# A change to a kernel

A Trainium2 kernel in raw Bass. Each change is traced through the code before it is run; then its result is given, and at the end why.

## The inputs

From the reference program:

~~~python
kernel_name = 'mk_recurrent_d2_jaxref_r8_7e23df'
~~~

The reference program's inputs, by name, type and shape:

~~~text
L0_attn_x: float32 [2, 1024, 128]
L0_ffn_signatures_raw: float32 [64, 128]
L0_ffn_knot_values: float32 [8]
L0_ffn_temperature: float32 [1]
L0_ffn_compress_w1: float32 [128, 32]
L0_ffn_compress_b1: float32 [32]
L0_ffn_compress_w2: float32 [32, 2]
L0_ffn_compress_b2: float32 [2]
L0_ffn_spline_w1: float32 [64, 2, 16]
L0_ffn_spline_b1: float32 [64, 16]
L0_ffn_spline_w2: float32 [64, 16, 1]
L0_ffn_spline_b2: float32 [64, 1]
L0_ffn_directions: float32 [64, 128]
L0_ffn_norm_gamma: float32 [128]
L0_ffn_norm_beta: float32 [128]
L0_ffn_output_scale: float32 [1]
L1_attn_W_q: float32 [128, 128]
L1_attn_W_k: float32 [128, 128]
L1_attn_W_v: float32 [128, 128]
L1_attn_W_o: float32 [128, 128]
L1_attn_gn_weight: float32 [128]
L1_attn_gn_bias: float32 [128]
L1_ffn_gate_w: float32 [128, 8]
L1_ffn_gate_b: float32 [8]
L1_ffn_w1: float32 [8, 128, 512]
L1_ffn_b1: float32 [8, 512]
L1_ffn_w2: float32 [8, 512, 128]
L1_ffn_b2: float32 [8, 128]
~~~

## The kernel

This version passes the check below. Parts that the changes do not touch are left out, as marked.

~~~python
from contextlib import ExitStack
import concourse.bass as bass
from concourse import mybir
F32 = mybir.dt.float32
BF16 = mybir.dt.bfloat16
U32 = mybir.dt.uint32
ALU = mybir.AluOpType
ACT = mybir.ActivationFunctionType
AX = mybir.AxisListType
P = 128
D = 128
NB, SEQ = 2, 1024
N = NB * SEQ
NT = N // P
TB = SEQ // P
QT = 4
NQ = NT // QT
QW = QT * P
EPS = 1e-5
NTILES, TPC = 64, 8
NCL = NTILES // TPC
NKNOT = 8
COMP, GRID = 32, 16
NSC = NTILES + NCL
TW1, TB1, TW2, TB2, TDIR = 0, 2 * GRID, 3 * GRID, 4 * GRID, 4 * GRID + 1
TABW = TDIR + D
H, DH = 16, 8
C = 32
CT, CQ, CB = P // C, QW // C, SEQ // C
NG, GH = 4, 4
NE, CAP, F = 8, 80, 512
FT = F // P
SLOTS = NE * CAP
NOWHERE = 2 * N
CONST_COLS = {}
def _layout():
    at = 0
# ... lines 38 to 44 stand in the diff
CONST_W = _layout()
def kernel_program(nc, L0_attn_x, L0_ffn_signatures_raw, L0_ffn_knot_values, L0_ffn_temperature,
                   L0_ffn_compress_w1, L0_ffn_compress_b1, L0_ffn_compress_w2, L0_ffn_compress_b2,
                   L0_ffn_spline_w1, L0_ffn_spline_b1, L0_ffn_spline_w2, L0_ffn_spline_b2,
                   L0_ffn_directions, L0_ffn_norm_gamma, L0_ffn_norm_beta, L0_ffn_output_scale,
# ... lines 50 to 54 left out
    with ExitStack() as ctx:
        def sb(name, shape, dt=F32):
            return ctx.enter_context(nc.sbuf_tensor(name, shape, dt))
        def sem(name):
            return ctx.enter_context(nc.semaphore(name))
        bank = [ctx.enter_context(nc.psum_tensor(f"bank{i}", [P, 512], F32)) for i in range(8)]
        bank_filled = [sem(f"bank{i}_filled") for i in range(8)]
        bank_emptied = [sem(f"bank{i}_emptied") for i in range(8)]
        cst = sb("cst", [P, CONST_W])
        def K(name, parts=P):
            at, w = CONST_COLS[name]
            return cst[0:parts, at:at + w]
        x = sb("x", [P, NT, D])
        xn = sb("xn", [P, NT, D + 1])
        prob = sb("prob", [P, NT, D])
        xnT = sb("xnT", [P, N])
        pT = sb("pT", [P, N])
        ebuf = sb("ebuf", [P, 2, TB, QW])
        stats = sb("stats", [P, NT, 6])
        mv = sb("mv", [P, NT, 2])
        veps = sb("veps", [P, NT])
        rstd = sb("rstd", [P, NT])
        sumexp = sb("sumexp", [P, NT])
        rsum = sb("rsum", [P, NT])
        lse = sb("lse", [P, NT])
        nlse = sb("nlse", [P, NT])
        negent = sb("negent", [P, NT])
        nexp = sb("nexp", [P, NT])
        s0 = sb("s0", [P, NT, D + 1])
        ratio = sb("ratio", [P, NT])
# ... lines 85 to 90 left out
        temp = sb("temp", [P, 2])
        cw1 = sb("cw1", [P, COMP])
        cb1 = sb("cb1", [COMP, 1])
        cw2 = sb("cw2", [COMP, 2])
        cb2 = sb("cb2", [P, 2])
        hT_room = sb("hT_room", [P, N])
        hT = hT_room[0:COMP, :]
        comp = sb("comp", [P, NT, 2])
        table = sb("table", [NTILES, TABW])
        gamma = sb("gamma", [P, D])
        beta = sb("beta", [P, D])
        oscale = sb("oscale", [P, 1])
# ... lines 103 to 108 left out
        sel8 = sb("sel8", [P, NT, 8])
# ... lines 110 to 113 left out
        small = sb("small", [P, 6, NT * 8])
# ... lines 115 to 117 left out
        xn2 = sb("xn2", [P, NT, D])
        wT = sb("wT", [P, 4, P])
        wraw = xn2[:, 0:4, :]
# ... lines 121 to 128 left out
        gpt = sb("gpt", [P, 3, NT])
        idx_f = sb("idx_f", [CAP, NE, 6])
        idx_t = sb("idx_t", [CAP, 3, NE])
# ... lines 132 to 137 stand in the diff
        xn2T = xnT
        w1 = sb("w1", [P, NE, F])
        w2 = sb("w2", [P, NE, FT, D])
        kexp = pT[:, :].rearrange("p (c a) -> p c a", c=CQ)
        qexp = ebuf[:, 0].rearrange("p a b -> p (a b)")[:, NG * QW:2 * NG * QW].rearrange("p (c a) -> p c a", c=CQ)
        vexp = [hT_room[:, :].rearrange("p (c a) -> p c a", c=CQ),
                xn[:, :, :].rearrange("p a b -> p (a b)")[:, 0:N].rearrange("p (c a) -> p c a", c=CQ)]
        smask = ebuf[:, 0].rearrange("p a b -> p (a b)")[:, 0:NG * QW].rearrange("p (c g i) -> p c g i", c=CQ, g=NG)
# ... lines 146 to 151 left out
        def q_keep(q):
            return cal_a[:, :, :, :].rearrange("p a b c -> p (a b c)")[:, QW * (q % 2):QW * (q % 2) + QW]
        kd = y[:, 0:TB, :]
        vtok = sc[:, :, :].rearrange("p a b -> p (a b)")[:, 0:TB * D].rearrange("p (t d) -> p t d", t=TB)
        kvm = prob[:, 0:TB, :].rearrange("p a b -> p (a b)").rearrange("p (e c) -> p e c", e=C)
        state = prob[:, TB:NT, :].rearrange("p a b -> p (a b)").rearrange("p (e c) -> p e c", e=C)
        dtab = s0[:, :, :].rearrange("p a b -> p (a b)")[:, 0:C * CB]
        yT = oneT_room
        slot_mask = picked_room[:, :].bitcast(BF16).rearrange("p (t s) -> p t s", t=NT)
        g_tok = picked_room[:, 0:NT * D].rearrange("p (t d) -> p t d", t=NT)
        ident_in = sem("ident_in")
# ... lines 163 to 168 stand in the diff
        dve_step = sem("dve_step")
        pool_step = sem("pool_step")
        var_ready = sem("var_ready")
        rstd_ready = sem("rstd_ready")
        xn_ready = sem("xn_ready")
        exp_ready = sem("exp_ready")
        lse_ready = sem("lse_ready")
        nlse_ready = sem("nlse_ready")
        p_ready = sem("p_ready")
        negent_ready = sem("negent_ready")
# ... lines 179 to 184 left out
        cal_in = sem("cal_in")
        cal_exp = sem("cal_exp")
# ... lines 187 to 189 left out
        silu_ready = sem("silu_ready")
        x2_ready = sem("x2_ready")
        xn2_ready = sem("xn2_ready")
        rows_stored = sem("rows_stored")
# ... lines 194 to 209 left out
        g_in = [sem(f"g_in{q}") for q in range(NQ)]
# ... lines 211 to 215 left out
        quarters = range(NQ)
        turns = {
            0: ["sigT", "xnT0", "xnT2", "oneT0", "oneT2", "xn2T0", "xn2T2", "b1T", "QT0", "vrep0.1", "vrep0.3", "QT1", "vrep1.1", "vrep1.3",
# ... lines 219 to 228 stand in the diff
        last = {2: ["s2_2"], 3: ["s2_3"], 4: ["gn1"], 5: ["gd1"]}
        for i in range(NG):
# ... lines 231 to 237 stand in the diff
        def psum(name):
            return bank[turn[name][0]]
        def free(pe, name):
            b, n = turn[name]
            assert in_order[b].pop(0) == name, name
            if n:
                pe.wait_ge(bank_emptied[b], n)
            return bank[b]
        def filled(eng, name):
            b, n = turn[name]
            eng.wait_ge(bank_filled[b], n + 1)
            return bank[b]
        def moved(eng, name):
            b, n = turn[name]
            eng.wait_ge(bank_emptied[b], n + 1)
        block = ctx.enter_context(nc.Block())
        def bc(ap, shape):
            return ap.to_broadcast(shape)
        @block.sync
        def _(sp):
            i0, iw = CONST_COLS["ident"]
            xr = L0_attn_x.rearrange("b (t p) d -> p (b t) d", p=P)
            for q in range(NQ):
                sp.dma_start(x[:, QT * q:QT * q + QT, :], xr[:, QT * q:QT * q + QT, :]).then_inc(x_in[q], 16)
# ... lines 262 to 267 stand in the diff
            sp.dma_start(gnw[:, 1:2], L1_attn_gn_bias.unsqueeze(1)).then_inc(w_in, 16)
            sp.dma_start(gate_w[:, :], L1_ffn_gate_w).then_inc(w_in, 16)
            sp.dma_start(gate_b[:, :], L1_ffn_gate_b.partition_broadcast(P)).then_inc(w_in, 16)
            sp.dma_start(b1raw[:, :], L1_ffn_b1.rearrange("e (f p) -> (e f) p", p=P)).then_inc(w_in, 16)
            sp.dma_start(b2r[:, :, :], L1_ffn_b2.partition_broadcast(CAP)).then_inc(moe_in, 16)
            sp.dma_start(w1[:, :, :], L1_ffn_w1.rearrange("e d f -> d e f")).then_inc(moe_in, 16)
            sp.dma_start(w2[:, :, :, :], L1_ffn_w2.rearrange("e (f p) d -> p e f d", p=P)).then_inc(moe_in, 16)
# ... lines 275 to 283 stand in the diff
            for q in range(NQ):
                sp.dma_start(g_tok[:, QT * q:QT * q + QT, :], growv[:, QT * q:QT * q + QT, :]).then_inc(g_in[q], 16)
            outr = out_rows.rearrange("(t p) d -> p t d", p=P)
# ... lines 287 to 293 stand in the diff
        def _(pool):
            n_step = [0]
            def link(ins):
                n_step[0] += 1
                ins.then_inc(pool_step, 1)
                pool.wait_ge(pool_step, n_step[0])
            uses = [0]
            def inv_sqrt(out_ap, var_ap, n, parts=P):
# ... lines 302 to 312 stand in the diff
            for b in range(NB):
                ts = slice(TB * b, TB * b + TB)
                inv_sqrt(rstd[:, ts], mv[:, ts, 1], TB)
                pool.wait_ge(yhat_ready, b + 1)
# ... lines 317 to 332 stand in the diff
            inv_sqrt(gns[:, 0, 6:7], gns[:, 0, 5:6], 1)
            pool.wait_ge(silu2_ready, 1)
            pool.wait_ge(zeros_stored, 16)
# ... lines 336 to 338 left out
            inv_sqrt(gns[:, 1, 6:7], gns[:, 1, 5:6], 1)
        @block.scalar
        def _(act):
# ... lines 342 to 358 stand in the diff
                act.wait_ge(xn_ready, q + 2)
                act.activation(prob[:, ts, :], xn[:, ts, 0:D], ACT.Exp).then_inc(exp_ready, 1)
                filled(act, f"xnT{q}")
                act.activation(xnT[:, QW * q:QW * q + QW], psum(f"xnT{q}")[:, :], ACT.Copy).then_inc(bank_emptied[turn[f"xnT{q}"][0]], 1)
            for q in range(NQ):
                filled(act, f"sc{q}")
                act.activation(sc[:, QT * q:QT * q + QT, :], psum(f"sc{q}")[:, :].rearrange("p (a b) -> p a b", a=QT)[:, :, 0:NSC],
                               ACT.Copy).then_inc(bank_emptied[turn[f"sc{q}"][0]], 1)
            act.wait_ge(temp_ready, 1)
            moved(act, "sc3")
            act.activation(small[:, 0, :].rearrange("p (a b) -> p a b", b=8), sc[:, :, NTILES:NSC], ACT.Exp,
                           scale=temp[:, 1:2]).then_inc(cal_exp, 1)
            act.wait_ge(p_ready, NQ)
            act.activation(lse[:, :], sumexp[:, :], ACT.Ln).then_inc(lse_ready, 1)
# ... lines 373 to 381 stand in the diff
                    filled(act, f"A{QT * (half - 1) - 1}")
                for j in range(TB):
                    filled(act, f"S{b}.{h}.{j}")
                    act.activation(ebuf[:, half % 2, j, :], psum(f"S{b}.{h}.{j}")[:, :], ACT.Exp,
                                   bias=nlse[:, TB * b + j:TB * b + j + 1]).then_inc(bank_emptied[2 + j % 2], 1)
            def attention_copy(h):
                for i in range(QT):
                    t = QT * h + i
                    filled(act, f"A{t}")
                    act.activation(s0[:, t, :], psum(f"A{t}")[:, 0:D + 1], ACT.Copy).then_inc(bank_emptied[4 + t % 2], 1)
            def ffn_silu(b):
                act.wait_ge(yaff_ready, b + 1)
# ... lines 394 to 411 stand in the diff
            for i in range(8):
# ... lines 413 to 425 stand in the diff
                act.activation(xn2T[:, QW * q:QW * q + QW], psum(f"xn2T{q}")[:, :], ACT.Copy).then_inc(bank_emptied[turn[f"xn2T{q}"][0]], 1)
            def output_copy(q):
                filled(act, f"y{q}")
                act.activation(yT[:, QW * q:QW * q + QW], psum(f"y{q}")[:, :], ACT.Copy).then_inc(bank_emptied[7], 1)
            def value_copies(b):
                for k in range(2):
                    q = 2 * b + k
                    filled(act, f"vtok{q}")
                    act.activation(vtok[:, QT * k:QT * k + QT, :], psum(f"vtok{q}")[:, :].rearrange("p (a b) -> p a b", a=QT),
                                   ACT.Copy).then_inc(bank_emptied[turn[f"vtok{q}"][0]], 1)
            def spread(q):
                filled(act, f"KT{q}")
                if q:
                    filled(act, f"R{q - 1}.{NG - 1}")
                for m in range(GH):
                    ins = act.activation(kexp[:, :, C * m:C * m + C], psum(f"KT{q}")[:, :].rearrange("p (c j) -> p c j", c=CQ),
                                         ACT.Copy, scale=K("mask_k")[:, m:m + 1])
                ins.then_inc(bank_emptied[1], 1)
# ... lines 444 to 458 left out
            act.activation(b1T[:, :], psum("b1T")[:, 0:NE * FT], ACT.Copy).then_inc(bank_emptied[0], 1)
            act.wait_ge(lg_ready, 1)
            act.activation(small[:, 1, :], small[:, 0, :], ACT.Exp).then_inc(lgexp_ready, 1)
# ... lines 462 to 478 left out
        def _(pe):
            idt = K("ident")
            pe.wait_ge(ident_in, 16)
            def done(ins, name):
                ins.then_inc(bank_filled[turn[name][0]], 1)
# ... lines 484 to 497 left out
            for q in range(NQ):
                pe.wait_ge(xn_ready, q + 2)
                transposes(f"xnT{q}", [xn[:, QT * q + i, 0:D] for i in range(QT)])
                if q == 1:
                    pe.wait_ge(sigT_ready, 1)
# ... lines 503 to 509 stand in the diff
                ob = free(pe, f"h0_{q}")
                done(pe.matmul(ob[0:COMP, :], cw1[:, :], xnT[:, QW * q:QW * q + QW], start=True, stop=True), f"h0_{q}")
            def components():
                ob = free(pe, "comp")
                for t in range(NT):
                    if t % QT == 0:
                        moved(pe, f"h0_{t // QT}")
                    ins = pe.matmul(ob[:, 2 * t:2 * t + 2], hT[:, P * t:P * t + P], cw2[:, :], start=True, stop=True)
                done(ins, "comp")
            def scores(b, h):
                for j in range(TB):
                    name = f"S{b}.{h}.{j}"
                    ob = free(pe, name)
                    t = TB * b + j
                    done(pe.matmul(ob[:, :], xnT[:, P * t:P * t + P], pT[:, SEQ * b + QW * h:SEQ * b + QW * h + QW],
                                   start=True, stop=True), name)
            def values(b, h):
                half = 2 * b + h
                for i in range(QT):
                    t = QT * half + i
                    ob = free(pe, f"A{t}")
                    for j in range(TB):
                        if i == 0:
                            moved(pe, f"S{b}.{h}.{j}")
                        ins = pe.matmul(ob[:, 0:D + 1], ebuf[:, half % 2, j, P * i:P * i + P], xn[:, TB * b + j, :],
                                        start=(j == 0), stop=(j == TB - 1))
                    done(ins, f"A{t}")
            def pick_rows():
                pe.wait_ge(onehot_ready, 1)
                for q in range(NQ):
                    transposes(f"oneT{q}", [onehot[:, QT * q + i, :] for i in range(QT)])
                for i in range(NT // 2):
                    name = f"pick{i}"
                    ob = free(pe, name)
                    moved(pe, f"oneT{2 * i // QT}")
                    for k in range(2):
# ... lines 546 to 571 stand in the diff
                for t in range(TB * b, TB * b + TB):
                    if t % QT == 0:
                        moved(pe, f"xn2T{t // QT}")
                    ins = pe.matmul(ob[:, NE * t:NE * t + NE], xn2T[:, P * t:P * t + P], gate_w[:, :], start=True, stop=True)
                if b == NB - 1:
# ... lines 577 to 588 left out
            def chunk_products(b):
                for k in range(2):
                    moved(pe, f"ktok{2 * b + k}")
                    moved(pe, f"vtok{2 * b + k}")
                for c in range(CT):
                    ob = free(pe, f"KV{b}.{c}")
                    rows = slice(C * c, C * c + C)
                    for t in range(TB):
                        for g in range(NG):
                            cols = slice(C * g, C * g + C)
                            ins = pe.matmul(ob[cols, C * t:C * t + C], kd[rows, t, cols], vtok[rows, t, cols],
                                            start=True, stop=True, tile_position=(C * c, C * g))
                    done(ins, f"KV{b}.{c}")
# ... lines 602 to 676 left out
            def expert_out(e):
                name = f"eo{e // 2}"
                ob = free(pe, name) if e % 2 == 0 else psum(name)
# ... lines 680 to 689 left out
                    t = QT * q + i
                    ins = pe.matmul(ob[:, P * i:P * i + P], yT[:, P * t:P * t + P], wT[:, 3, :], start=True, stop=True)
                done(ins, f"s2_{q}")
# ... lines 693 to 701 stand in the diff
            chunk_scores(0)
            chunk_inputs(1)
            chunk_outputs(0)
# ... lines 705 to 707 left out
            chunk_products(1)
# ... lines 709 to 734 left out
        def _(dve):
            n_step = [0]
            def link(ins):
                n_step[0] += 1
                ins.then_inc(dve_step, 1)
                dve.wait_ge(dve_step, n_step[0])
# ... lines 741 to 745 left out
            def tile_stats(src, ts):
                for t in ts:
                    ins = dve.bn_stats(stats[:, t, :], src[:, t, 0:D])
                link(ins)
                for t in ts:
                    ins = dve.bn_aggr(mv[:, t, :], stats[:, t, :])
                return variances(ins)
            def normalize(q):
                dve.wait_ge(rstd_ready, q + 1)
# ... lines 755 to 773 left out
            dve.tensor_copy(sigT[:, 0:NTILES], psum("sigT")[:, 0:NTILES]).then_inc(bank_emptied[0], 1)
# ... lines 775 to 777 left out
            dve.scalar_tensor_tensor(out=sigT[:, NTILES:NSC], in0=clsum[:, 0:NCL], scalar=0.0, in1=clsum[:, NCL:2 * NCL],
                                     op0=ALU.is_gt, op1=ALU.subtract).then_inc(sigT_ready, 1)
# ... lines 780 to 783 left out
            link(dve.tensor_scalar(temp[:, 0:1], temp[:, 0:1], 1e-6, None, ALU.add))
            link(dve.reciprocal(temp[:, 1:2], temp[:, 0:1]))
            dve.tensor_scalar(temp[:, 1:2], temp[:, 1:2], -1.0, None, ALU.mult).then_inc(temp_ready, 1)
            link(dve.tensor_tensor(dknots[:, 0:7], knots[:, 1:8], knots[:, 0:7], ALU.subtract))
            for q in quarters:
                ts = slice(QT * q, QT * q + QT)
                dve.wait_ge(exp_ready, q + 1)
                link(dve.tensor_reduce(sumexp[:, ts], prob[:, ts, :], AX.X, ALU.add))
                link(dve.reciprocal(rsum[:, ts], sumexp[:, ts]))
                dve.tensor_tensor(prob[:, ts, :], prob[:, ts, :], bc(rsum[:, ts].unsqueeze(2), [P, QT, D]), ALU.mult).then_inc(p_ready, 1)
            W = NT * 8
            rows = lambda i: small[:, i, :]
# ... lines 796 to 801 stand in the diff
                ge = cal_a[:, :, :, :].rearrange("p t a b -> p (t a) b")
                hot = cal_b[:, :, :, :].rearrange("p t a b -> p (t a) b")
                part = cal_a[:, :, :, :].rearrange("p t a b -> p (t a) b")[:, :, 0:7]
                link(dve.tensor_tensor(ge, bc(rows(1).unsqueeze(2), [P, W, 8]), bc(K("thr").unsqueeze(1), [P, W, 8]), ALU.is_ge))
                link(dve.tensor_tensor(hot, ge[:, :, 0:7], ge[:, :, 1:8], ALU.subtract))
                link(dve.tensor_reduce(rows(2), ge[:, :, 1:7], AX.X, ALU.add))
                link(dve.tensor_tensor(rows(1), rows(1), rows(2), ALU.subtract))
                link(dve.tensor_tensor(part, hot, bc(dknots[:, 0:7].unsqueeze(1), [P, W, 7]), ALU.mult))
                link(dve.tensor_reduce(rows(2), part, AX.X, ALU.add))
                link(dve.tensor_tensor(part, hot, bc(knots[:, 0:7].unsqueeze(1), [P, W, 7]), ALU.mult))
                link(dve.tensor_reduce(rows(3), part, AX.X, ALU.add))
                link(dve.tensor_tensor(rows(1), rows(1), rows(2), ALU.mult))
                link(dve.tensor_tensor(gate8[:, :, :].rearrange("p a b -> p (a b)"), rows(1), rows(3), ALU.add))
            def first_max(out8, values):
# ... lines 816 to 819 left out
                return dve.tensor_tensor(out8, r3(4), bc(row16[:, 0, :].unsqueeze(2), [P, NT, 8]), ALU.is_equal)
            calibrate(0)
            link(first_max(ohc[:, :, :], gate8[:, :, :]))
            link(dve.tensor_tensor(cal_a[:, :, :, :], sc[:, :, 0:NTILES].rearrange("p t (c l) -> p t c l", c=NCL),
                                   bc(ohc[:, :, :].unsqueeze(3), [P, NT, NCL, TPC]), ALU.mult))
            dve.tensor_reduce(sel8[:, :, :], cal_a[:, :, :, :].rearrange("p t c l -> p t l c"), AX.X, ALU.add).then_inc(cal_in, 1)
            calibrate(1)
            link(first_max(ohl[:, :, :], gate8[:, :, :]))
            dve.tensor_tensor(onehot[:, :, :].rearrange("p t (c l) -> p t c l", c=NCL),
                              bc(ohc[:, :, :].unsqueeze(3), [P, NT, NCL, TPC]),
                              bc(ohl[:, :, :].unsqueeze(2), [P, NT, NCL, TPC]), ALU.mult).then_inc(onehot_ready, 1)
            filled(dve, "comp")
            dve.tensor_tensor(comp[:, :, :], psum("comp")[:, 0:2 * NT].rearrange("p (a b) -> p a b", b=2),
                              bc(cb2[:, :].unsqueeze(1), [P, NT, 2]), ALU.add).then_inc(bank_emptied[6], 1)
# ... lines 834 to 845 stand in the diff
            col = lambda at: picked[:, :, at:at + GRID]
            dve.tensor_tensor(spl[:, 0], col(TW1), bc(comp[:, :, 0:1], [P, NT, GRID]), ALU.mult)
            link(dve.tensor_tensor(spl[:, 1], col(TW1 + GRID), bc(comp[:, :, 1:2], [P, NT, GRID]), ALU.mult))
            link(dve.tensor_tensor(spl[:, 0], spl[:, 0], spl[:, 1], ALU.add))
            link(dve.tensor_tensor(spl[:, 0], spl[:, 0], col(TB1), ALU.add))
            link(dve.scalar_tensor_tensor(out=spl[:, 1], in0=spl[:, 0], scalar=0.0, in1=col(TW2), op0=ALU.max, op1=ALU.mult))
# ... lines 852 to 858 stand in the diff
                    ins = dve.scalar_tensor_tensor(out=y[:, t, :], in0=picked[:, t, TDIR:TABW], scalar=row16[:, 1, t:t + 1],
                                                   in1=xn[:, t, 0:D], op0=ALU.mult, op1=ALU.add)
                link(ins)
                n = tile_stats(y, tr)
                dve.wait_ge(rstd_ready, n)
# ... lines 864 to 893 stand in the diff
            dve.tensor_tensor(r3(2), psum("lg")[:, 0:W].rearrange("p (a b) -> p a b", b=NE),
                              bc(gate_b[:, :].unsqueeze(1), [P, NT, NE]), ALU.add).then_inc(bank_emptied[6], 1)
            moved(dve, "lg")
            link(dve.tensor_reduce(row16[:, 2, :], r3(2), AX.X, ALU.max))
            dve.tensor_tensor(r3(0), r3(2), bc(row16[:, 2, :].unsqueeze(2), [P, NT, NE]), ALU.subtract).then_inc(lg_ready, 1)
            dve.wait_ge(lg_ready, 1)
            first_max(ohc[:, :, :], r3(0)).then_inc(exp_mask_ready, 1)
            def chunk_products(b):
                for c in range(CT):
                    filled(dve, f"KV{b}.{c}")
                    dve.tensor_tensor(kvm.rearrange("p e (t c) -> p e t c", c=CT)[:, :, :, c],
                                      psum(f"KV{b}.{c}")[:, 0:C * TB].rearrange("p (t e) -> p e t", e=C),
                                      bc(K("mask_kv").unsqueeze(2), [P, C, TB]), ALU.mult).then_inc(bank_emptied[2 + c], 1)
            def chunk_states(b):
                for c in range(CT):
# ... lines 909 to 911 left out
                dve.tensor_tensor_scan(flat(state), dtab, flat(kvm), 0.0, ALU.mult, ALU.add).then_inc(state_ready, 1)
            def chunk_operands(q):
# ... lines 914 to 916 left out
                dve.tensor_tensor(q_keep(q).rearrange("p (c i) -> p c i", c=CQ), psum(f"QT{q}")[:, :].rearrange("p (c i) -> p c i", c=CQ),
                                  bc(K("decay_q").unsqueeze(1), [P, CQ, C]), ALU.mult).then_inc(bank_emptied[0], 1)
                moved(dve, f"QT{q}")
                for i in range(QT):
                    name = f"vrep{q}.{i}"
                    filled(dve, name)
                    dve.tensor_tensor(vexp[q % 2][:, CT * i:CT * i + CT, :], psum(name)[:, :].rearrange("p (c a) -> p c a", c=CT),
                                      bc(K("mask_v").unsqueeze(1), [P, CT, P]), ALU.mult).then_inc(bank_emptied[turn[name][0]], 1)
            def chunk_decays(q):
                if q:
                    filled(dve, f"y{q - 1}")
                for k in range(QT):
                    name = f"R{q}.{k}"
                    filled(dve, name)
                    dve.tensor_tensor(smask[:, CT * k:CT * k + CT, :, :].rearrange("p c g i -> p c (g i)"),
                                      psum(name)[:, :].rearrange("p (c a) -> p c a", c=CT),
                                      bc(K("decay_s").unsqueeze(1), [P, CT, P]), ALU.mult).then_inc(bank_emptied[2 + k], 1)
            def dispatch_positions():
                filled(dve, "tot")
                dve.tensor_copy(rows(3).rearrange("p (e t) -> p e t", e=NE),
                                psum("tot")[:, 0:W].rearrange("p (t e) -> p e t", e=NE)).then_inc(bank_emptied[7], 1)
                moved(dve, "tot")
                link(dve.tensor_tensor_scan(rows(4), K("reset"), rows(3), 0.0, ALU.mult, ALU.add))
                link(dve.tensor_tensor(rows(5), rows(4), rows(3), ALU.subtract))
                filled(dve, "cum")
                dve.tensor_tensor(r3(2), psum("cum")[:, 0:W].rearrange("p (t e) -> p t e", e=NE),
                                  rows(5).rearrange("p (e t) -> p t e", e=NE), ALU.add).then_inc(bank_emptied[6], 1)
# ... lines 944 to 951 left out
            def slot_masks():
                for t in range(NT):
                    dve.tensor_scalar(slot_mask[:, t, :], K("iota"), slotv[:, t:t + 1], None, ALU.is_equal).then_inc(slotmask_ready, 1)
# ... lines 955 to 957 left out
                dve.tensor_copy(info[:, :, 0:2], K("ids").rearrange("p (t k) -> p t k", k=2))
# ... lines 959 to 964 left out
            def slot_indices():
                filled(dve, "idx")
                dve.tensor_copy(idx_f[:, :, :], psum("idx")[0:CAP, 0:8 * NE].rearrange("p (e k) -> p e k", e=NE)[:, :, 0:6])\
                    .then_inc(bank_emptied[6], 1)
# ... lines 969 to 974 left out
                link(dve.tensor_tensor(idx_t[:, 2, :], idx_t[:, 1, :], K("oob", CAP), ALU.mult))
# ... lines 976 to 982 left out
            def norm_middle(b):
                gv = lambda a, w=1: gns[:, b, a:a + w]
                filled(dve, f"gn{b}")
                dve.tensor_copy(gv(2, 2), psum(f"gn{b}")[:, 0:2]).then_inc(bank_emptied[turn[f"gn{b}"][0]], 1)
                moved(dve, f"gn{b}")
                link(dve.tensor_tensor(gv(8), gv(0), gv(2), ALU.subtract))
                dve.tensor_tensor(gv(4), gv(8), gv(8), ALU.mult).then_inc(gn_dev, 1)
            def norm_end(b):
                gv = lambda a, w=1: gns[:, b, a:a + w]
                filled(dve, f"gd{b}")
                dve.tensor_tensor(gv(5), psum(f"gd{b}")[:, 0:1], gv(3), ALU.add).then_inc(bank_emptied[turn[f"gd{b}"][0]], 1)
                moved(dve, f"gd{b}")
                n = variances(dve.tensor_copy(gv(9), gv(5)))
                dve.wait_ge(rstd_ready, n)
# ... lines 997 to 1000 left out
            def gather_copies():
                for h in range(2):
                    filled(dve, f"xgT{h}")
                    dve.tensor_copy(xgT[:, 4 * h:4 * h + 4, :], psum(f"xgT{h}")[:, 0:4 * CAP].rearrange("p (e c) -> p e c", e=4))\
                        .then_inc(bank_emptied[turn[f"xgT{h}"][0]], 1)
            def hidden_sum(e):
                name = f"h{e}"
                filled(dve, name)
                dve.tensor_tensor(hb[:, e % 4], psum(name)[:, 0:FT * CAP].rearrange("p (f c) -> p f c", f=FT),
                                  bc(b1T[:, FT * e:FT * e + FT].unsqueeze(2), [P, FT, CAP]), ALU.add)\
                    .then_inc(bank_emptied[turn[name][0]], 1)
            def expert_sum(h):
                es = slice(2 * h, 2 * h + 2)
                filled(dve, f"eo{h}")
                dve.tensor_tensor(eo[:, es, :], psum(f"eo{h}")[0:CAP, 0:2 * D].rearrange("p (e d) -> p e d", e=2), b2r[:, es, :], ALU.add)\
                    .then_inc(bank_emptied[0], 1)
# ... lines 1017 to 1022 left out
            def finish(q):
                ts = slice(QT * q, QT * q + QT)
                filled(dve, f"s2_{q}")
                dve.wait_ge(g_in[q], 16)
                dve.tensor_tensor(g_tok[:, ts, :], psum(f"s2_{q}")[:, :].rearrange("p (a b) -> p a b", a=QT), g_tok[:, ts, :], ALU.mult)\
                    .then_inc(bank_emptied[turn[f"s2_{q}"][0]], 1)
                moved(dve, f"s2_{q}")
                dve.tensor_tensor(x[:, ts, :], x[:, ts, :], g_tok[:, ts, :], ALU.add).then_inc(fin_ready, 1)
# ... lines 1031 to 1065 left out
def constants():
    import numpy as np
    p = np.arange(P)
    gamma = 1.0 - 2.0 ** (-5.0 - np.arange(H))
# ... lines 1070 to 1075 left out
    for g in range(NG):
        c["decay_s"][:, C * g:C * g + C] = np.where(i[None, :] >= j[:, None], gamma[GH * g + m][:, None] ** -j[:, None], 0)
# ... lines 1078 to 1081 left out
    c["decay_k"][:] = gamma[p // DH][None, :] ** (C - j)[:, None]
    c["decay_q"][:] = gamma[p // DH][:, None] ** i[None, :] / np.sqrt(DH)
    c["gamma_c"][:] = gamma[p // DH][:, None] ** C
    c["thr"][:] = [-1] + list(range(1, NKNOT - 1)) + [1e30]
    c["rev"][:] = np.arange(NE, 0, -1)
    c["slot0"][:] = CAP * np.arange(NE) - 1
# ... lines 1088 to 1094 stand in the diff
        c["repeat"][:, P * k:P * k + P] = p[:, None] == C * k + (p % C)[None, :]
    return np.concatenate([c[k] for k in CONST_COLS], axis=1).astype(np.float32)
_INS = ['L0_attn_x', 'L0_ffn_signatures_raw', 'L0_ffn_knot_values', 'L0_ffn_temperature', 'L0_ffn_compress_w1',
        'L0_ffn_compress_b1', 'L0_ffn_compress_w2', 'L0_ffn_compress_b2', 'L0_ffn_spline_w1', 'L0_ffn_spline_b1',
        'L0_ffn_spline_w2', 'L0_ffn_spline_b2', 'L0_ffn_directions', 'L0_ffn_norm_gamma', 'L0_ffn_norm_beta',
        'L0_ffn_output_scale', 'L1_attn_W_q', 'L1_attn_W_k', 'L1_attn_W_v', 'L1_attn_W_o', 'L1_attn_gn_weight',
# ... lines 1101 to 1119 left out
~~~

## The check

Each version is built for the chip and then run in the instruction-level simulator with its race detector on. The run must end, and the outputs must be finite and agree with the reference within bounds. A version can fail by a data race, a semaphore race, a deadlock, NaN or inf, wrong values, a read of memory that it has not written, or a refusal by the build. The simulator fills memory that was never written with NaN and refuses most reads of bytes that still belong to an earlier tile.

## Change 1, to the kernel above

~~~diff
--- before.py
+++ after.py
@@ -38,7 +38,7 @@
     for name, width in (("ident", P), ("tri", P), ("ones", P), ("avg8", P), ("decay_s", NG * C),
                         ("mask_v", P), ("mask_kv", C), ("mask_k", GH), ("mask_q", NG), ("decay_k", P), ("decay_q", C),
                         ("gamma_c", 1), ("thr", NKNOT), ("rev", NE), ("slot0", NE), ("iota", SLOTS),
-                        ("ids", NT * 2), ("neghalf", NT), ("oob", NE), ("reset", NE * NT), ("repeat", CT * P)):
+                        ("ids", NT * 2), ("oob", NE), ("reset", NE * NT), ("repeat", CT * P)):
         CONST_COLS[name] = (at, width)
         at += width
     return at
@@ -132,6 +132,7 @@
         idx_load = sb("idx_load", [CAP, NE], U32)
         idx_store = sb("idx_store", [CAP, NE], U32)
         gprob = sb("gprob", [CAP, NE])
+        neghalf = sb("neghalf", [P, NT])
         zeros = sb("zeros", [P, D])
         gns = sb("gns", [P, NB, 16])
         gnst = sb("gnst", [P, NQ, 6])
@@ -163,6 +164,7 @@
         consts_in = sem("consts_in")
         x_in = [sem(f"x_in{q}") for q in range(NQ)]
         sig_in = sem("sig_in")
+        hidden_in = sem("hidden_in")
         ffn_in = sem("ffn_in")
         w_in = sem("w_in")
         moe_in = sem("moe_in")
@@ -219,10 +221,10 @@
                 "ktok3", "QT2", "vrep2.1", "vrep2.3", "eo0", "eo1", "QT3", "vrep3.1", "vrep3.3", "eo2", "eo3"],
             1: ["xnT1", "xnT3", "pT0", "pT2", "wT", "oneT1", "oneT3", "xn2T1", "xn2T3", "KT0", "KT1", "ktok2", "KT2",
                 "xgT0", "h0", "h2", "h4", "h6", "KT3", "s2_1"],
-            6: ["sc0", "sc2", "pT1", "h0_0", "h0_2", "comp"] + [f"pick{i}" for i in range(0, NT // 2, 2)]
+            6: ["sc0", "sc2", "h0_0", "h0_2", "comp"] + [f"pick{i}" for i in range(0, NT // 2, 2)]
                + ["lg", "cum", "vrep0.0", "vrep0.2", "vrep1.0", "vrep1.2", "idx", "vtok3", "vrep2.0", "vrep2.2", "xgT1", "h1", "h3", "gn0", "gd0",
                   "h5", "h7", "vrep3.0", "vrep3.2", "s2_0"],
-            7: ["sc1", "sc3", "pT3", "h0_1", "h0_3"] + [f"pick{i}" for i in range(1, NT // 2, 2)]
+            7: ["sc1", "sc3", "h0_1", "h0_3"] + [f"pick{i}" for i in range(1, NT // 2, 2)]
                + ["vtok0", "tot", "y0", "vtok2", "y1", "y2", "y3"],
         }
         extra = {2: ["ktok0"], 3: ["ktok1"], 4: ["vtok1"], 5: []}
@@ -231,7 +233,7 @@
             if i < 2:
                 head = [f"S{b}.{h}.{j}" for b in range(NB) for h in range(2) for j in range(i, TB, 2)]
             else:
-                head = [f"A{t}" for t in range(i - 2, NT, 2)]
+                head = [f"pT{2 * i - 3}"] + [f"A{t}" for t in range(i - 2, NT, 2)]
             turns[2 + i] = head + extra[2 + i] + [f"KV0.{i}", f"R0.{i}", f"R1.{i}", f"KV1.{i}", f"R2.{i}", f"R3.{i}"] + last[2 + i]
         turn = {name: (b, n) for b, names in turns.items() for n, name in enumerate(names)}
         in_order = {b: list(names) for b, names in turns.items()}
@@ -262,6 +264,16 @@
                 if q == 0:
                     sp.dma_start(cst[:, i0:i0 + iw], consts[:, i0:i0 + iw]).then_inc(ident_in, 16)
             sp.dma_start(cst[:, iw:], consts[:, iw:]).then_inc(consts_in, 16)
+            for dst, src in ((cw2[:, :], L0_ffn_compress_w2), (cb2[:, :], L0_ffn_compress_b2.partition_broadcast(P)),
+                             (oscale[:, :], L0_ffn_output_scale.partition_broadcast(P)),
+                             (gamma[:, :], L0_ffn_norm_gamma.partition_broadcast(P)),
+                             (beta[:, :], L0_ffn_norm_beta.partition_broadcast(P)),
+                             (table[:, TW1:TB1], L0_ffn_spline_w1.rearrange("t i g -> t (i g)")),
+                             (table[:, TB1:TW2], L0_ffn_spline_b1),
+                             (table[:, TW2:TB2], L0_ffn_spline_w2.rearrange("t g o -> t (g o)")),
+                             (table[:, TB2:TDIR], L0_ffn_spline_b2),
+                             (table[:, TDIR:TABW], L0_ffn_directions)):
+                sp.dma_start(dst, src).then_inc(ffn_in, 16)
             for j, w in enumerate((L1_attn_W_q, L1_attn_W_k, L1_attn_W_v, L1_attn_W_o)):
                 sp.dma_start(wraw[:, j, :], w).then_inc(w_in, 16)
             sp.dma_start(gnw[:, 0:1], L1_attn_gn_weight.unsqueeze(1)).then_inc(w_in, 16)
@@ -275,9 +287,9 @@
             sp.wait_ge(zeros_ready, 1)
             sp.dma_start(rows_g.rearrange("(t p) d -> p t d", p=P), bc(zeros[:, :].unsqueeze(1), [P, NT, D])).then_inc(zeros_stored, 16)
             rows = rows_xn2.rearrange("(t p) w -> p t w", p=P)
-            for b in range(NB):
-                ts = slice(TB * b, TB * b + TB)
-                sp.wait_ge(xn2_ready, b + 1)
+            for q in range(NQ):
+                ts = slice(QT * q, QT * q + QT)
+                sp.wait_ge(xn2_ready, q + 1)
                 sp.dma_start(rows[:, ts, :], xn2[:, ts, :]).then_inc(rows_stored, 16)
             sp.wait_ge(g_stored, 16 * NE)
             growv = rows_g.rearrange("(t p) d -> p t d", p=P)
@@ -287,7 +299,7 @@
             for q in range(NQ):
                 sp.wait_ge(fin_ready, q + 1)
                 sp.dma_start(outr[:, QT * q:QT * q + QT, :], x[:, QT * q:QT * q + QT, :]).then_inc(out_stored, 16)
-            sp.wait_ge(rows_stored, 16 * NB)
+            sp.wait_ge(rows_stored, 16 * NQ)
             sp.wait_ge(zeros_stored, 16)
             sp.wait_ge(out_stored, 16 * NQ)
         @block.gpsimd
@@ -302,11 +314,11 @@
                 uses[0] += 1
                 pool.wait_ge(var_ready, uses[0])
                 link(pool.tensor_scalar(veps[0:parts, 0:n], var_ap, EPS, None, ALU.add))
-                pool.tensor_tensor(out_ap, veps[0:parts, 0:n], K("neghalf")[0:parts, 0:n], ALU.pow).then_inc(rstd_ready, 1)
+                pool.tensor_tensor(out_ap, veps[0:parts, 0:n], neghalf[0:parts, 0:n], ALU.pow).then_inc(rstd_ready, 1)
                 pool.wait_ge(rstd_ready, uses[0])
+            link(pool.memset(neghalf[:, :], -0.5))
             pool.memset(xn[:, :, D:D + 1], 1.0).then_inc(xn_ready, 1)
             pool.memset(zeros[:, :], 0.0).then_inc(zeros_ready, 1)
-            pool.wait_ge(consts_in, 16)
             for q in range(NQ):
                 ts = slice(QT * q, QT * q + QT)
                 inv_sqrt(rstd[:, ts], mv[:, ts, 1], QT)
@@ -317,16 +329,17 @@
                 link(pool.tensor_tensor(y[:, ts, :], y[:, ts, :], bc(gamma[:, :].unsqueeze(1), [P, TB, D]), ALU.mult))
                 pool.tensor_tensor(y[:, ts, :], y[:, ts, :], bc(beta[:, :].unsqueeze(1), [P, TB, D]), ALU.add)\
                     .then_inc(yaff_ready, 1)
-            for b in range(NB):
-                ts = slice(TB * b, TB * b + TB)
-                inv_sqrt(rstd[:, ts], mv[:, ts, 1], TB)
-                if b == 0:
-                    pool.wait_ge(x2_ready, 1)
+            for q in range(NQ):
+                ts = slice(QT * q, QT * q + QT)
+                inv_sqrt(rstd[:, ts], mv[:, ts, 1], QT)
+                if q == 1:
+                    pool.wait_ge(consts_in, 16)
+                    pool.wait_ge(x2_ready, 2)
                     link(pool.memset(dtab, 0.0))
                     link(pool.tensor_scalar(dtab, dtab, K("gamma_c"), None, ALU.add))
                     pool.memset(dtab.rearrange("p (e c) -> p e c", c=CB)[:, :, 0:1], 0.0).then_inc(dtab_ready, 1)
             pool.wait_ge(idx_ready, 1)
-            pool.wait_ge(rows_stored, 16 * NB)
+            pool.wait_ge(rows_stored, 16 * NQ)
             for e in range(NE):
                 pool.indirect_dma_start(xg[:, e, :], None, rows_xn2, bass.IndirectOffsetOnAxis(ap=idx_load[:, e:e + 1], axis=0))\
                     .then_inc(xg_in, 16)
@@ -342,17 +355,8 @@
             act.dma_start(sig[:, 0, :], L0_ffn_signatures_raw).then_inc(sig_in, 16)
             act.dma_start(temp[:, 0:1], L0_ffn_temperature.partition_broadcast(P)).then_inc(temp_in, 16)
             act.dma_start(knots[:, :], L0_ffn_knot_values.partition_broadcast(P)).then_inc(temp_in, 16)
-            for dst, src in ((cw1[:, :], L0_ffn_compress_w1), (cb1[:, :], L0_ffn_compress_b1.unsqueeze(1)),
-                             (cw2[:, :], L0_ffn_compress_w2), (cb2[:, :], L0_ffn_compress_b2.partition_broadcast(P)),
-                             (oscale[:, :], L0_ffn_output_scale.partition_broadcast(P)),
-                             (gamma[:, :], L0_ffn_norm_gamma.partition_broadcast(P)),
-                             (beta[:, :], L0_ffn_norm_beta.partition_broadcast(P)),
-                             (table[:, TW1:TB1], L0_ffn_spline_w1.rearrange("t i g -> t (i g)")),
-                             (table[:, TB1:TW2], L0_ffn_spline_b1),
-                             (table[:, TW2:TB2], L0_ffn_spline_w2.rearrange("t g o -> t (g o)")),
-                             (table[:, TB2:TDIR], L0_ffn_spline_b2),
-                             (table[:, TDIR:TABW], L0_ffn_directions)):
-                act.dma_start(dst, src).then_inc(ffn_in, 16)
+            act.dma_start(cw1[:, :], L0_ffn_compress_w1).then_inc(hidden_in, 16)
+            act.dma_start(cb1[:, :], L0_ffn_compress_b1.unsqueeze(1)).then_inc(hidden_in, 16)
             act.preload_act_table(ACT.Exp)
             for q in range(NQ):
                 ts = slice(QT * q, QT * q + QT)
@@ -373,9 +377,20 @@
             act.wait_ge(lse_ready, 1)
             act.activation(nlse[:, :], lse[:, :], ACT.Copy, scale=-1.0).then_inc(nlse_ready, 1)
             act.wait_ge(nlse_ready, 1)
-            for q in range(NQ):
+            def hidden_gelu0(q):
+                filled(act, f"h0_{q}")
+                act.activation(hT[:, QW * q:QW * q + QW], psum(f"h0_{q}")[0:COMP, :], ACT.Gelu, bias=cb1[:, 0:1])\
+                    .then_inc(bank_emptied[turn[f"h0_{q}"][0]], 1)
+            def probability_copy(q):
                 filled(act, f"pT{q}")
                 act.activation(pT[:, QW * q:QW * q + QW], psum(f"pT{q}")[:, :], ACT.Copy).then_inc(bank_emptied[turn[f"pT{q}"][0]], 1)
+            act.wait_ge(hidden_in, 16 * 2)
+            hidden_gelu0(0)
+            hidden_gelu0(1)
+            probability_copy(0)
+            probability_copy(1)
+            hidden_gelu0(2)
+            hidden_gelu0(3)
             def attention_exps(b, h):
                 half = 2 * b + h
                 if half >= 2:
@@ -394,18 +409,14 @@
                 ts = slice(TB * b, TB * b + TB)
                 act.activation(y[:, ts, :], y[:, ts, :], ACT.Silu).then_inc(silu_ready, 1)
             attention_exps(0, 0)
+            probability_copy(2)
+            probability_copy(3)
+            act.wait_ge(cal_in, 1)
+            act.activation(small[:, 0, :], sel8[:, :, :].rearrange("p a b -> p (a b)"), ACT.Exp, scale=temp[:, 1:2]).then_inc(cal_exp, 1)
             filled(act, "wT")
             act.activation(wT[:, :, :].rearrange("p a b -> p (a b)"), psum("wT")[:, :], ACT.Copy).then_inc(bank_emptied[1], 1)
             attention_copy(0)
-            act.wait_ge(ffn_in, 16 * 12)
-            for q in range(NQ):
-                filled(act, f"h0_{q}")
-                act.activation(hT[:, QW * q:QW * q + QW], psum(f"h0_{q}")[0:COMP, :], ACT.Gelu, bias=cb1[:, 0:1])\
-                    .then_inc(bank_emptied[turn[f"h0_{q}"][0]], 1)
-            act.wait_ge(cal_in, 1)
-            act.activation(small[:, 0, :], sel8[:, :, :].rearrange("p a b -> p (a b)"), ACT.Exp, scale=temp[:, 1:2]).then_inc(cal_exp, 1)
             attention_exps(0, 1)
-            attention_copy(1)
             moved(act, "comp")
             cflat = comp[:, :, :].rearrange("p a b -> p (a b)")
             act.activation(cflat, cflat, ACT.Tanh).then_inc(comp_ready, 1)
@@ -413,13 +424,14 @@
                 filled(act, f"pick{i}")
                 act.activation(picked[:, 2 * i:2 * i + 2, :], psum(f"pick{i}")[:, 0:2 * TABW].rearrange("p (a b) -> p a b", a=2),
                                ACT.Copy).then_inc(bank_emptied[turn[f"pick{i}"][0]], 1)
+            attention_copy(1)
             attention_exps(1, 0)
+            attention_exps(1, 1)
             act.wait_ge(negent_ready, 1)
             act.activation(nexp[:, :], negent[:, :], ACT.Exp, scale=-1.0).then_inc(nexp_ready, 1)
             ffn_silu(0)
+            ffn_silu(1)
             attention_copy(2)
-            attention_exps(1, 1)
-            ffn_silu(1)
             attention_copy(3)
             def transposed_copy(q):
                 filled(act, f"xn2T{q}")
@@ -503,7 +515,7 @@
                 if q:
                     signature_scores(q - 1)
             signature_scores(NQ - 1)
-            for q in range(NQ):
+            def probabilities(q):
                 pe.wait_ge(p_ready, q + 1)
                 transposes(f"pT{q}", [prob[:, QT * q + i, :] for i in range(QT)])
             def hidden(q):
@@ -546,26 +558,33 @@
                         t = 2 * i + k
                         ins = pe.matmul(ob[:, TABW * k:TABW * k + TABW], oneT[:, P * t:P * t + P], table[:, :], start=True, stop=True)
                     done(ins, name)
+            pe.wait_ge(hidden_in, 16 * 2)
+            hidden(0)
+            hidden(1)
+            probabilities(0)
+            probabilities(1)
+            hidden(2)
+            hidden(3)
             moved(pe, "pT1")
             scores(0, 0)
+            probabilities(2)
+            probabilities(3)
             pe.wait_ge(w_in, 16 * 9)
             transposes("wT", [wraw[:, j, :] for j in range(4)])
             values(0, 0)
-            pe.wait_ge(ffn_in, 16 * 12)
-            for q in quarters:
-                hidden(q)
             scores(0, 1)
+            pe.wait_ge(ffn_in, 16 * 10)
             components()
+            pick_rows()
             values(0, 1)
-            pick_rows()
             moved(pe, "pT3")
             scores(1, 0)
+            scores(1, 1)
             values(1, 0)
-            scores(1, 1)
             values(1, 1)
             def layer1_input(b):
-                pe.wait_ge(xn2_ready, b + 1)
                 for q in (2 * b, 2 * b + 1):
+                    pe.wait_ge(xn2_ready, q + 1)
                     transposes(f"xn2T{q}", [xn2[:, QT * q + i, :] for i in range(QT)])
             def router_logits(b):
                 ob = free(pe, "lg") if b == 0 else psum("lg")
@@ -693,9 +712,9 @@
             layer1_input(0)
             keys_values(0)
             router_logits(0)
+            chunk_products(0)
             layer1_input(1)
             router_logits(1)
-            chunk_products(0)
             transposes("b1T", [b1raw[:, :]])
             count_experts()
             chunk_inputs(0)
@@ -796,6 +815,7 @@
             r3 = lambda i: small[:, i, :].rearrange("p (a b) -> p a b", b=8)
             def calibrate(n):
                 dve.wait_ge(cal_exp, n + 1)
+                dve.wait_ge(consts_in, 16)
                 link(dve.tensor_scalar(rows(1), rows(0), 1.0, None, ALU.add))
                 link(dve.reciprocal(rows(1), rows(1)))
                 link(dve.tensor_scalar(rows(1), rows(1), float(NKNOT - 1), None, ALU.mult))
@@ -834,12 +854,6 @@
             for q in quarters:
                 filled(dve, f"oneT{q}")
                 dve.tensor_copy(oneT[:, QW * q:QW * q + QW], psum(f"oneT{q}")[0:NTILES, :]).then_inc(bank_emptied[q % 2], 1)
-            dve.wait_ge(p_ready, NQ)
-            dve.wait_ge(lse_ready, 1)
-            for t in range(NT):
-                ins = dve.scalar_tensor_tensor(out=y[:, t, :], in0=xn[:, t, 0:D], scalar=lse[:, t:t + 1], in1=prob[:, t, :],
-                                               op0=ALU.subtract, op1=ALU.mult, accum_out=negent[:, t:t + 1])
-            ins.then_inc(negent_ready, 1)
             for i in (6, 7):
                 moved(dve, f"pick{i}")
             dve.wait_ge(comp_ready, 1)
@@ -852,7 +866,6 @@
             link(dve.tensor_reduce(row16[:, 1, :], spl[:, 1], AX.X, ALU.add))
             link(dve.tensor_tensor(row16[:, 1, :], row16[:, 1, :], picked[:, :, TB2], ALU.add))
             link(dve.tensor_scalar(row16[:, 1, :], row16[:, 1, :], oscale[:, 0:1], None, ALU.mult))
-            dve.wait_ge(negent_ready, 1)
             for b in range(NB):
                 tr = range(TB * b, TB * b + TB)
                 for t in tr:
@@ -864,30 +877,39 @@
                 for t in tr:
                     ins = dve.tensor_scalar(y[:, t, :], y[:, t, :], mv[:, t, 0:1], rstd[:, t:t + 1], ALU.subtract, ALU.mult)
                 ins.then_inc(yhat_ready, 1)
+            dve.wait_ge(p_ready, NQ)
+            dve.wait_ge(lse_ready, 1)
+            for t in range(NT):
+                ins = dve.scalar_tensor_tensor(out=xn2[:, t, :], in0=xn[:, t, 0:D], scalar=lse[:, t:t + 1], in1=prob[:, t, :],
+                                               op0=ALU.subtract, op1=ALU.mult, accum_out=negent[:, t:t + 1])
+            ins.then_inc(negent_ready, 1)
             def decayed_keys(b):
                 for k in range(2):
                     q = 2 * b + k
                     filled(dve, f"ktok{q}")
                     dve.tensor_tensor(kd[:, QT * k:QT * k + QT, :], psum(f"ktok{q}")[:, :].rearrange("p (a b) -> p a b", a=QT),
                                       bc(K("decay_k").unsqueeze(1), [P, QT, P]), ALU.mult).then_inc(bank_emptied[turn[f"ktok{q}"][0]], 1)
+            dve.wait_ge(negent_ready, 1)
             dve.wait_ge(nexp_ready, 1)
-            for b in range(NB):
-                ts = slice(TB * b, TB * b + TB)
-                for t in (TB * b + TB - 2, TB * b + TB - 1):
+            for q in quarters:
+                ts = slice(QT * q, QT * q + QT)
+                for t in (QT * q + QT - 2, QT * q + QT - 1):
                     moved(dve, f"A{t}")
                 link(dve.tensor_tensor(ratio[:, ts], s0[:, ts, D], nexp[:, ts], ALU.mult))
                 link(dve.reciprocal(ratio[:, ts], ratio[:, ts]))
                 link(dve.tensor_tensor(ratio[:, ts], ratio[:, ts], nexp[:, ts], ALU.mult))
-                link(dve.tensor_tensor(s0[:, ts, 0:D], s0[:, ts, 0:D], bc(ratio[:, ts].unsqueeze(2), [P, TB, D]), ALU.mult))
-                dve.wait_ge(silu_ready, b + 1)
-                link(dve.tensor_tensor(s0[:, ts, 0:D], s0[:, ts, 0:D], y[:, ts, :], ALU.mult))
+                dve.wait_ge(silu_ready, q // 2 + 1)
+                for t in range(QT * q, QT * q + QT):
+                    ins = dve.scalar_tensor_tensor(out=s0[:, t, 0:D], in0=s0[:, t, 0:D], scalar=ratio[:, t:t + 1], in1=y[:, t, :],
+                                                   op0=ALU.mult, op1=ALU.mult)
+                link(ins)
                 dve.tensor_tensor(x[:, ts, :], x[:, ts, :], s0[:, ts, 0:D], ALU.add).then_inc(x2_ready, 1)
-                dve.wait_ge(x2_ready, b + 1)
-                n = tile_stats(x, range(TB * b, TB * b + TB))
-                if b:
+                dve.wait_ge(x2_ready, q + 1)
+                n = tile_stats(x, range(QT * q, QT * q + QT))
+                if q == NQ - 1:
                     decayed_keys(0)
                 dve.wait_ge(rstd_ready, n)
-                for t in range(TB * b, TB * b + TB):
+                for t in range(QT * q, QT * q + QT):
                     ins = dve.tensor_scalar(xn2[:, t, :], x[:, t, :], mv[:, t, 0:1], rstd[:, t:t + 1], ALU.subtract, ALU.mult)
                 ins.then_inc(xn2_ready, 1)
             filled(dve, "lg")
@@ -1088,7 +1110,6 @@
     c["iota"][:] = np.arange(SLOTS)
     c["ids"][:, 0::2] = p[:, None]
     c["ids"][:, 1::2] = P * np.arange(NT)
-    c["neghalf"][:] = -0.5
     c["oob"][:] = NOWHERE + p[:, None] * NE + np.arange(NE)
     c["reset"][:] = np.arange(NE * NT) % NT != 0
     for k in range(CT):
~~~

### Trace

1. The diff in order:
- Const column `neghalf` goes. SBUF `neghalf` [128,16] and semaphore `hidden_in` arrive.
- pT1 and pT3 move from banks 6 and 7 to the heads of banks 4 and 5.
- Ten `ffn_in` loads move to sync, and cw1/cb1 now count on `hidden_in`.
- xn2 row stores run per quarter, and `rows_stored` totals 16*NQ.
- Pool: memset of `neghalf`, later `consts_in` wait, quarter loop with dtab at q==1.
- Act: gelu, pT, cal, silu and pick copies reordered.
- PE: matching reorder, plus `chunk_products(0)` before `layer1_input(1)`.
- DVE: `consts_in` wait in `calibrate`; negent moves after yhat and writes xn2; the layer-0 tail runs per quarter with a fused multiply.

2. Const and space. The column held 16 fp32, or 64 bytes per partition, and the new tensor takes 64 bytes. `link(pool.memset(neghalf[:, :], -0.5))` waits on `pool_step` before any `pow`. The largest use is n=8 inside 16 columns, so it is covered.

3. Who still waits for constants? Pool's early wait used to cover DVE through `rstd_ready`. `calibrate` now has its own `consts_in` wait before `K("thr")`. Pool waits before `K("gamma_c")`. Printed Act uses of other constants (masks) follow `xn2_ready`, which follows DVE's wait. `ident` has `ident_in`.

4. ffn loads. The tuple holds cw2, cb2, oscale, gamma, beta and five table pieces: 10, matching `pe.wait_ge(ffn_in, 16 * 10)`. PE waits before `components()` (cw2) and `pick_rows()` (table). DVE reads cb2 after `filled(dve, "comp")`, and oscale later. Pool reads gamma/beta after `yhat_ready`, which is after that. cw1/cb1 have two increments and waits of 32 on both PE and Act.

5. Bank order against the `free` assertion. Bank 1: pT0, pT2, wT, oneT1, oneT3, as PE issues them. Bank 4: `2*2-3=1` gives pT1, then A0, A2...; bank 5: pT3, then A1. `probabilities(3)` precedes `values(0, 0)`. Bank 6: sc0, sc2, h0_0, h0_2, comp, picks; bank 7 likewise. Banks 2 and 3 get S0.0, S0.1, S1.0, S1.1 in that order. `moved(pe, "pT1")` is bank_emptied[4]>=1, and only the pT1 copy can be the first increment there. `moved(pe, "pT3")` is likewise bank 5 >= 1, already required by A1.

6. Act against PE, early. Act: gelu 0,1, pT0, pT1, gelu 2,3, exps(0,0), pT2, pT3, second cal exp, wT, A0-3, exps(0,1). PE: hidden 0,1, pT0,1, hidden 2,3, scores(0,0), pT2,3, wT, values(0,0), scores(0,1). h0_2 needs h0_0 emptied, which Act does earlier. `cal_in` needs calibrate(0), fed by the first `cal_exp`, which is earlier on Act. No cycle.

7. Middle part. PE: components, picks, values(0,1), scores(1,0), scores(1,1), values(1,0), values(1,1). comp is emptied by DVE after onehot, and onehot needs only cal_exp 2. A6 needs A4 emptied; Act gets there after the picks, which PE has already issued. exps(1,0) reuses ebuf half 0 after `filled` A3. exps(1,1) reuses half 1 after `filled` A7, done before scores(1,0). A10 needs A8 copied, which sits behind `negent_ready` and both silus. Those depend on DVE and Pool only, with picks already copied. It drains.

8. Negent into xn2. Tiles 0..3 are `wraw`; is PE finished with them? DVE first passes `moved(dve, "pick6")` and "pick7", whose copies follow PE pick matmuls issued after the wT transposes. The Trainium skill's TensorE page says matmuls complete in program order, so the reads are finished. The w_in loads precede them through PE's wait for 144 = 16*9. Later normalized writes come after `dve.wait_ge(negent_ready, 1)`. Pool may be working on y meanwhile; negent no longer touches y.

9. Quarter tail. For q=0, DVE waits A2, A3 (bank counts 3 and 3 including pT), then `silu_ready` 1. q=1 waits silu 1; q=2 and 3 wait silu 2. The fused form has s0 and y in SBUF, a [P,1] fp32 scalar ratio that was linked, and one link on the last tile before the add. DVE is strict FIFO, and the final increment is waited. The product is the same up to rounding. `x2_ready` reaches 1..4. In the printed lines Pool's calls on `rstd_ready` are 4, 2, 4, then 2 for gns; DVE makes the same number of stats rounds.

10. dtab. Flat s0 elements 0..1023 lie in tiles 0..7 (8*129=1032). Pool waits `x2_ready` 2, meaning q=0 and q=1 adds are complete. Tiles 8..15 are untouched. DVE's remaining s0 work is tiles 8 up, so nothing overlaps.

11. Rows. Each quarter's store follows `xn2_ready` q+1, Pool waits 64, and the final sync wait is 64. PE `layer1_input(0)` waits for 1 then 2, layer1_input(1) for 3 then 4.

12. decayed_keys(0) at q=3 writes kd = y tiles 0..7. Their reads were linked at q=1. It waits ktok0/ktok1, which PE issues after `xn2_ready` 2, already given at q=1. The A14/A15 copies precede transposed copies on Act and need only values(1,1).

13. Could `chunk_products(0)` ahead of `layer1_input(1)` deadlock? It needs ktok0/1 emptied (DVE at q=3, before the rstd wait) and vtok0/1 emptied by `value_copies(0)`. If Act copied xn2T2 before `value_copies(0)`, a cycle would form. Act's call order is in left-out lines. Printed definitions do not force that order: vtok0 and vtok1 are filled before xn2T2 on PE in both versions. Bank 4 places KV0.2 after vtok1, and banks 2 and 3 after ktok0/ktok1, consistent with PE's new order. No printed line shows a failure.

14. PSUM overlap there: KV0.c use banks 2..5, one row tile per bank, xn2T2/3 banks 0 and 1. Each is guarded by `free`. No conflict.

15. Weighing: no printed fault stands. The riskiest new access is negent's write over `wraw` in xn2, closed by the pick6/pick7 waits. The residual doubt is Act's unseen order against the moved chunk_products. The forecast is a pass.

Verdict before the run: it passes the check (chance of passing: 86 in 100).

### Result

The version passed the check.

## Why change 1 passed

A near version failed with a data race:

~~~text
RaceCondition: Single-core race (core 0)
READ(cst) without proper synchronization with prior op WRITE(cst) that updates consts_in to 16, but this READ only waited on consts_in >= 0. The prior op is SDMA packets on HWDGE queue of SP (qSPDynamicHW) engines 0,1,2,3,4,5,6,7,8,9,10,11,12,13,14,15 (#5 on engine 0).
Prior Instruction I-57 :  SP DMACopy out=[dt.float32@cst_set+128:[[2313, 128], [1, 2185]]] in=[dt.float32@in_consts_set+128:[[2313, 128], [1, 2185]]] queue=qSPDynamicHW mode=Copy oob_is_err=True cce_op=AluOpType.bypass single_packet=False ant_dge_precooked=True  update:S[consts_in]+=16
[cut]
~~~

From that version to this one:

~~~diff
--- before.py
+++ after.py
@@ -816,4 +816,5 @@
             def calibrate(n):
                 dve.wait_ge(cal_exp, n + 1)
+                dve.wait_ge(consts_in, 16)
                 link(dve.tensor_scalar(rows(1), rows(0), 1.0, None, ALU.add))
                 link(dve.reciprocal(rows(1), rows(1)))
~~~

The weakest place is the constant table. The old kernel had `pool.wait_ge(consts_in, 16)` before Pool's first `inv_sqrt`. DVE reached `K("thr")` only after waiting on `rstd_ready` in `normalize`, so that Pool wait also covered DVE's reads of `cst`. The change gives Pool its own `neghalf`, filled by a linked memset, and moves Pool's constants wait to `q == 1` of the later loop. The `rstd_ready` increments that DVE sees before `calibrate` then no longer say anything about `consts_in`.

The new `dve.wait_ge(consts_in, 16)` in `calibrate` restores the order before the `thr` read.

The near version lacks just that line. Its message names the write `I-57` to `cst`, 2185 columns wide (2313 less the 128 of `ident`), and a read that "only waited on consts_in >= 0". The reader is not named; it is likely the `K("thr")` compare in `calibrate(0)`, since `cal_exp` carries no wait on the constants.

The deciding rule is in the message and also in the Trainium skill's DMA page: of the completion semaphore's counts, only the full one says that the data has landed. Act uses of masks that are printed come after `xn2_ready`, which follows this DVE wait.

On a chip. No chip run of this version is shown, and a pass in the simulator leaves that open.

The trace in hindsight. The forecast was right. Step 3 decided it: "Pool's early wait used to cover DVE through `rstd_ready`", with the new wait ahead of `K("thr")`. The near run confirms that this line is needed. Step 15 ranked the negent write over `wraw` as riskiest; step 8 closes it from printed lines.

Recounted: 10 `ffn_in` loads, 9 `w_in` loads for 144, 1024 `dtab` elements inside 8*129 = 1032, bank counts of 3 for A2 and A3, and 64 for `rows_stored`.

Step 13 rested on Act's left-out call order. The pass settles that no deadlock occurs there in the simulator, but the unseen order itself remains unprinted.

To carry over. When a change moves or removes one engine's wait on a DMA semaphore, list every other engine whose reads of those bytes were ordered only through that engine's later increments, and find a wait for each before its first read.
